# Table-based attention block followed by a top-two mixture-of-experts feed-forward layer

A Trainium2 kernel in raw Bass, and a series of changes to it. Each change is traced through the code, then its result is given.

The kernel first builds a table of attention outputs, `Htab`, for 256 token values and 64 blocks, and then runs `STEPS` = 8 steps of 1024 tokens each. In a step the tensor engine gathers rows with one-hot matmuls, runs the router and three expert layers per pair, and writes PSUM banks named `B_H`, `B_X`, `B_L1`, `B_L2` and `B_Y`. The scalar engine empties most of these banks, the vector engine ranks experts and applies gates in `gate2`, gpsimd computes part of the layer norm, and the sync queue sends gates through `gate_dram` into `WB` and `GG`. The expert layers of step `s` mostly run `LAG` = 2 iterations behind its router work, so iteration `i` handles `s = i - LAG`. Each engine has its own program, and only counting semaphores such as `l1_ps`, `h1_sb`, `l2_ps`, `h2_sb` and `gt_sb` order them.

## The inputs

The reference program's inputs, by name, type and shape:

~~~text
x: int32 [64, 128]
fside_BS_t: float32 [64, 128]
L0_tok_weight: float32 [64, 256]
L0_attn_Wq: float32 [64, 512]
L0_attn_Wk: float32 [64, 512]
L0_attn_Wv: float32 [64, 512]
L0_attn_Wo: float32 [512, 64]
L0_ffn_router_w1: float32 [64, 32]
L0_ffn_router_b1: float32 [32]
L0_ffn_router_w2: float32 [32, 6]
L0_ffn_router_b2: float32 [6]
L0_ffn_expert_w1: float32 [6, 64, 64]
L0_ffn_expert_b1: float32 [6, 64]
L0_ffn_expert_w2: float32 [6, 64, 64]
L0_ffn_expert_b2: float32 [6, 64]
L0_ffn_expert_w3: float32 [6, 64, 64]
L0_ffn_expert_b3: float32 [6, 64]
~~~

## The kernel

This version passes the check below. Parts that the changes do not touch are left out, as marked.

~~~python
from contextlib import ExitStack
import concourse.bass as bass
from concourse import mybir
F32 = mybir.dt.float32
F32R = mybir.dt.float32r
BF16 = mybir.dt.bfloat16
I32 = mybir.dt.int32
ALU = mybir.AluOpType
ACT = mybir.ActivationFunctionType
AX = mybir.AxisListType
P = 128
D = 64
HEADS = 8
NV = 256
VK = NV // P
NB = 64
S = 128
E = 6
PAIRS = E // 2
EPS = 1e-5
SCALE = float(D) ** 0.5
CG = 8
NG = NV // CG
FB = 16
NF = D // FB
UG = 8
UNITS = NF * NG // UG
UPF = NG // UG
GS_RING, G2_RING, BD_RING = 3, 4, 3
UH = UG // 2
NC = 16
BH = NB // 2
HEAD_ORDER = (0, 2, 4, 6, 1, 3, 5, 7)
T_BANKS = (2, 3, 4, 0)
BANK_ORDER = (0, 2, 1, 3)
QT = 4
TB = 8
STEPS = NB // TB
TOK = TB * S
HT = TOK // 2
RT = 15
LAG = 2
RING = 4
H_RING = 5
C_ID, C_IOTA, C_MASK, C_SEL, C_BM, C_TIE, C_CA, C_CB, C_END = (
    0, 128, 130, 138, 138 + 192, 334, 370, 370 + NC, 370 + 2 * NC)
A_BITS, B_BITS = 0x33, 0xCC
def home(r, m):
    return 4 * (m // 2) + 2 * r + m % 2
def build(nc, x_flat, x_t, consts, tab, wk, wqt, wvt, wo, rw1, rb1, rw2, rb2,
          w1, b1, w2, b2, w3, b3, out):
    vo_dram = nc.dram_tensor("vo_scratch", (NV, HEADS, D), F32, kind="Internal").ap()
    gate_dram = nc.dram_tensor("gate_scratch", (RING, E, TOK), F32, kind="Internal").ap()
    ids_dram = nc.dram_tensor("ids_scratch", (1, NB * S), BF16, kind="Internal").ap()
    with ExitStack() as ctx:
        def sem(name):
            return ctx.enter_context(nc.semaphore(name))
        def sb(name, shape, dt=F32, where=ctx):
            return where.enter_context(nc.sbuf_tensor(name, shape, dt))
        PS = ctx.enter_context(nc.psum_tensor("PS", [P, 8, 512], F32))
# ... lines 61 to 74 left out
        BB = sb("BB", [D, 2, D], F32R)
# ... lines 76 to 78 left out
        A = sb("A", [P, NG // 2, NV], F32, att)
        VOr = sb("VOr", [P, NG // 2, D], F32, att)
        BD = [sb(f"BD{i}", [P, UH, QT, FB], F32, att) for i in range(BD_RING)]
# ... lines 82 to 103 left out
        WVO = sb("WVO", [P, HEADS, D], F32, setup)
        VOs = sb("VOs", [P, VK, HEADS * D], F32, setup)
        kT = sb("kT", [P, 4, NV], F32, setup)
        TS = sb("TS", [P, NG, CG, HEADS], F32, setup)
# ... lines 108 to 113 left out
        OH = [sb(f"OH{i}", [P, VK, TOK], BF16) for i in range(2)]
# ... lines 115 to 121 left out
        RH = sb("RH", [P, TOK // 4])
# ... lines 123 to 125 left out
        ex, second, g1, both = (sb(n, [P, TB, E]) for n in ("ex", "second", "g1", "both"))
        gate = sb("gate", [P, TB, E])
        rt = sb("rt", [P, 8, TB])
        GT = [sb(f"GT{i}", [TB * E, P]) for i in range(2)]
        WB = [sb(f"WB{i}", [P, PAIRS, TOK]) for i in range(RING)]
        GG = [sb(f"GG{i}", [D, HT]) for i in range(RING)]
        GP = sb("GP", [D, HT], F32R)
        H1 = [sb(f"H1{q}", [P, TOK]) for q in range(PAIRS)]
        H2g = [sb(f"H2g{q}", [P, TOK]) for q in range(PAIRS)]
        OT = sb("OT", [P, HT])
        Y = [sb(f"Y{i}", [P, TB, D]) for i in range(2)]
# ... lines 137 to 151 left out
        x_ld = [sem(f"x_ld{i}") for i in range(2)]
        oh_b, h_ps, h_sb = sem("oh_b"), sem("h_ps"), sem("h_sb")
        rem_ok, mid_ok, lo_ok, cut_dve, cut_pool = (sem(n) for n in ("rem_ok", "mid_ok", "lo_ok", "cut_dve", "cut_pool"))
        ln_dve, ln_act, ln_pool = sem("ln_dve"), sem("ln_act"), sem("ln_pool")
        x_ps, x_sb, rh_ps, rh_sb = (sem(n) for n in ("x_ps", "x_sb", "rh_ps", "rh_sb"))
        rl_ps, rt_dve, ex_act, gate_ready, gt_ps, gt_sb = (sem(n) for n in (
            "rl_ps", "rt_dve", "ex_act", "gate_ready", "gt_ps", "gt_sb"))
        gate_st = [sem(f"gate_st{i}") for i in range(2)]
        wb_ld = [[sem(f"wb_ld{i}{q}") for q in range(PAIRS)] for i in range(RING)]
        gg_ld = [sem(f"gg_ld{i}") for i in range(RING)]
        gg_zero, gp_hi, gp_ready = sem("gg_zero"), sem("gp_hi"), sem("gp_ready")
        l1_ps, h1_sb, l2_ps, h2_sb, l3_ps, ot_sb, y_ps, y_sb = (sem(n) for n in (
            "l1_ps", "h1_sb", "l2_ps", "h2_sb", "l3_ps", "ot_sb", "y_ps", "y_sb"))
        y_st = [sem(f"y_st{i}") for i in range(2)]
        B_G, B_LG, B_O, B_OT = 0, 4, 4, 6
        B_H, B_X, B_L1, B_L2, B_Y = 0, 1, 3, 5, 7
        def x_load(eng, i):
            eng.dma_start(xb[i % 2][:], ids_dram[:, i * TOK:(i + 1) * TOK].broadcast_to([P, TOK]))\
               .then_inc(x_ld[i % 2], 16)
        def send_unit(eng, n):
            half = n // 2
            if half == 2 and n % 2 == 0:
                eng.wait_ge(cnt_ld, 32)
            if half >= G2_RING and n % 2 == 0:
                eng.wait_ge(o_ps, 4 * ((half - G2_RING) // 2 + 1))
            for m in BANK_ORDER:
# ... lines 178 to 181 left out
        def bank_sent(eng, n, m):
            eng.wait_ge(sent[n % GS_RING][m], 16 * (n // GS_RING + 1))
        def part_of(tab, i):
            return tab[:, :, i * TB:(i + 1) * TB, :].rearrange("p k b f -> p k (b f)")
        def upper(ap):
            return ap.bitcast(BF16).rearrange("p k b (f two) -> p k b f two", two=2)[:, :, :, :, 1]
        def last_of(ap, i):
            return ap[:, :, i * TB:(i + 1) * TB, (NF - 1) * FB:]
        def two_banks(b):
            return PS[:, b:b + 2, :].rearrange("p b n -> p (b n)")
        def l2_bank(q):
            return B_X if q == 2 else B_L2
        def contraction_after(n):
            fg, r = divmod(n, UPF)
            if fg == 0 or r < 2:
                return ()
            m = 4 * (fg - 1) + 2 * (r - 2)
            return (m, m + 1)
        def o_bank(m):
            return B_O + m % 2 if m < 4 * NF - 2 else B_G + m % 2
        def over(ap, n):
            return ap.unsqueeze(2).broadcast_to([ap.shape[0], ap.shape[1], n])
        def head_pair(ap, b):
            h = HEAD_ORDER[2 * b]
            return ap[:, :, :, h:h + 3:2].rearrange("p g c h -> p h g c")
        block = ctx.enter_context(nc.Block())
        @block.sync
        def _(sp):
# ... lines 210 to 239 left out
            x_load(sp, 3)
            for i in range(STEPS + LAG):
                if i < STEPS:
                    if i + 4 < STEPS:
                        sp.wait_ge(oh_b, VK * (i + 3))
                        x_load(sp, i + 4)
                    sp.wait_ge(gt_sb, i + 1)
                    if i >= RING:
                        for q in range(PAIRS):
                            sp.wait_ge(wb_ld[i % RING][q], 32 * (i // RING))
                        sp.wait_ge(gg_ld[i % RING], 128 * (i // RING))
                    sp.dma_start(gate_dram[i % RING].rearrange("e (t k) -> t e k", k=S),
                                 GT[i % 2][:]).then_inc(gate_st[i % 2], 16)
                    sp.wait_ge(gate_st[i % 2], 16 * (i // 2 + 1))
                    if i >= RING:
                        sp.wait_ge(h2_sb, PAIRS * (i - RING + 1))
                        sp.wait_ge(gp_ready, i - RING + 1)
                    for q in range(PAIRS):
                        for e in range(2):
                            src = gate_dram[i % RING][2 * q + e:2 * q + e + 1].broadcast_to([D, TOK])
# ... lines 260 to 262 left out
                    for w in range(2):
                        for u in range(2):
                            for z in range(2):
                                sp.dma_start(
                                    GG[i % RING][32 * w + 12 * u + 6 * z:32 * w + 12 * u + 6 * z + 6, :],
                                    gate_dram[i % RING][:, u * HT:(u + 1) * HT],
                                ).then_inc(gg_ld[i % RING], 16)
                if i >= LAG:
                    s = i - LAG
                    sp.wait_ge(y_sb, s + 1)
                    sp.dma_start(out[s * TB:(s + 1) * TB].rearrange("t p f -> p t f"),
                                 Y[s % 2][:]).then_inc(y_st[s % 2], 16)
            for i in range(2):
                sp.wait_ge(y_st[i], 16 * (STEPS // 2))
        @block.gpsimd
        def _(pool):
            pool.memset(mhalf[:], -0.5).then_inc(const_ready, 1)
            for u in range(2):
                pool.dma_start(W2s[u * D:(u + 1) * D].rearrange("h q e f -> h (q e) f"),
                               w2.rearrange("e h f -> h e f")).then_inc(ld_w2, 16)
            pool.wait_ge(ln0, 4)
            pool.tensor_scalar(lnt[:, 2, :], lnt[:, 1, :], 1.0 / D, EPS, ALU.mult, ALU.add).then_inc(ln0_pool, 1)
            pool.wait_ge(ln0_pool, 1)
            pool.wait_ge(const_ready, 1)
            pool.tensor_tensor(lnt[:, 3, :], lnt[:, 2, :], mhalf[:, 0:VK], ALU.pow).then_inc(ln0_pool, 1)
            for n in range(UNITS):
                send_unit(pool, n)
            pool.wait_ge(o_ps, NF * 4)
            pool.wait_ge(h_tab, NF * 4 * VK)
            for i in range(RING):
                pool.memset(GG[i][:], 0.0).then_inc(gg_zero, 1)
            def cut(i):
                pool.tensor_tensor(rem_s[1][:], last_of(Htab[:], i), last_of(upper(Htab[:]), i), ALU.subtract)\
                    .then_inc(cut_pool, 1)
                pool.wait_ge(cut_pool, 3 * i - 2)
                pool.tensor_copy(last_of(Hmid[:], i), rem_s[1][:]).then_inc(cut_pool, 1)
                pool.wait_ge(cut_pool, 3 * i - 1)
                pool.tensor_tensor(last_of(Hlo[:], i), rem_s[1][:], last_of(Hmid[:], i), ALU.subtract)\
                    .then_inc(cut_pool, 1)
            def normalise(i):
                pool.wait_ge(ln_dve, 4 * i + 3)
                pool.wait_ge(cut_pool, 3 * min(i + 1, STEPS - 1))
                if i - 2 >= LAG:
                    pool.wait_ge(gp_ready, i - 1 - LAG)
                pool.tensor_scalar(st[:, 2, :], st[:, 1, :], EPS, None, ALU.add).then_inc(ln_pool, 1)
                pool.wait_ge(ln_pool, 2 * i + 1)
                pool.tensor_tensor(st[:, 3, :], st[:, 2, :], mhalf[:], ALU.pow).then_inc(ln_pool, 1)
            pool.wait_ge(gg_zero, RING)
            cut(1)
            normalise(0)
            pool.wait_ge(ln_pool, 2)
            cut(2)
            for i in range(STEPS + LAG):
                s = i - LAG
                if i + 1 < STEPS:
                    normalise(i + 1)
                if s >= 0:
                    pool.wait_ge(gp_hi, s + 1)
                    if i + 1 < STEPS:
                        pool.wait_ge(ln_pool, 2 * (i + 2))
                    elif s >= 1:
                        pool.wait_ge(gp_ready, s)
                    pool.tensor_tensor(GP[32:D], GG[s % RING][32:D], GP[32:D].bitcast(F32), ALU.subtract)\
                        .then_inc(gp_ready, 1)
                if i + 3 < STEPS:
                    if s >= 0:
                        pool.wait_ge(gp_ready, s + 1)
                    else:
                        pool.wait_ge(ln_pool, 2 * (i + 2))
                    cut(i + 3)
        @block.scalar
        def _(act):
# ... lines 335 to 342 left out
            act.wait_ge(nT_ps, 1)
            act.activation(nT[:], PS[:, 6, 0:NV], ACT.Copy).then_inc(nT_sb, 1)
            act.wait_ge(wvo_ps, 1)
            for odd in range(2):
                act.activation(WVO[:, odd::2, :], PS[:, 5 + 2 * odd, 0:4 * D].rearrange("p (h o) -> p h o", o=D),
                               ACT.Copy).then_inc(wvo_sb, 1)
            for k in range(VK):
                act.wait_ge(vo_ps, k + 1)
                act.activation(VOs[:, k, :], PS[:, 6 + k, :], ACT.Copy).then_inc(vo_sb, 1)
            for b, n in ((0, 1), (1, 3)):
                act.wait_ge(t_ps, n)
                act.activation(head_pair(TS[:], b),
                               PS[:, T_BANKS[b], :].rearrange("p (h g c) -> p h g c", h=2, c=CG), ACT.Copy)\
                   .then_inc(t_act, 1)
            for r in range(UPF):
# ... lines 358 to 360 left out
            def o_evac(m):
                act.wait_ge(o_ps, m + 1)
                if m >= 2:
                    act.wait_ge(ot_ps, m - 1)
                act.activation(O1[m % 2][:], PS[:, o_bank(m), :], ACT.Relu).then_inc(o_sb, 1)
            def middle(q, k):
                act.wait_ge(rem_ok, VK * q + k + 1)
                act.activation(Hmid[:, k, :, q * FB:(q + 1) * FB], rem[:, k], ACT.Copy).then_inc(mid_ok, 1)
            for n in range(UNITS):
                for j in (0, 1):
                    if n >= GS_RING:
                        bank_sent(act, n - GS_RING, j)
                    act.wait_ge(g_ps, QT * n + BANK_ORDER.index(j) + 1)
                    act.activation(Gs[n % GS_RING][:, j, :], PS[:, B_G + j, :], ACT.Copy).then_inc(gs_act, 1)
                if n % UPF in (1, 2) and n > 2 * UPF:
                    middle(n // UPF - 2, n % UPF - 1)
                for m in contraction_after(n):
# ... lines 378 to 380 left out
            for m in range(4 * (NF - 1), 4 * NF):
                o_evac(m)
            def relu1(s, q):
                act.wait_ge(l1_ps, PAIRS * s + q + 1)
                if s >= 1:
                    act.wait_ge(l2_ps, PAIRS * (s - 1) + q + 1)
                for u in range(2):
                    ins = act.activation(H1[q][:, u * HT:(u + 1) * HT], PS[:, B_L1 + u, :], ACT.Relu,
                                         bias=b1_s[:, u, q:q + 1])
                ins.then_inc(h1_sb, 1)
            def take_h(i):
                act.wait_ge(h_ps, i + 1)
                if i >= H_RING:
                    act.wait_ge(y_sb, i - H_RING + 1)
                act.activation(H2[i % H_RING][:].rearrange("p t f -> p (t f)"), PS[:, B_H, :], ACT.Copy)\
                   .then_inc(h_sb, 1)
            def gates_hi(s):
                act.wait_ge(gg_ld[s % RING], 128 * (s // RING + 1))
                if s >= 1:
                    act.wait_ge(l3_ps, s)
                act.activation(GP[:], GG[s % RING][:], ACT.Copy).then_inc(gp_hi, 1)
            def squares(i):
                act.wait_ge(ln_dve, 4 * i + 2)
                act.activation(sq[:], xc[:], ACT.Square, scale=1.0 / SCALE).then_inc(ln_act, 1)
            def rows_out(i):
                act.wait_ge(x_ps, i + 1)
                if i >= RING:
                    act.wait_ge(l1_ps, PAIRS * (i - RING + 1))
                act.activation(X2[i % RING][:], PS[:, B_X, :], ACT.Copy).then_inc(x_sb, 1)
            act.wait_ge(ld_b, 48)
            act.wait_ge(ld_r, 64)
            take_h(0)
            squares(0)
            take_h(1)
            rows_out(0)
            for i in range(STEPS + LAG):
                a, b, s, ahead = i < STEPS, i >= LAG, i - LAG, i + 1 < STEPS
                if ahead:
                    squares(i + 1)
                if a:
                    act.wait_ge(rh_ps, i + 1)
                    if i >= 1:
                        act.wait_ge(rl_ps, i)
                    act.activation(RH[:], PS[:, B_X + 1, 0:TOK // 4], ACT.Relu, bias=rb1_s[:, 0:1]).then_inc(rh_sb, 1)
                if s > 0:
                    relu1(s, 1)
                if b:
                    gates_hi(s)
                if a:
                    act.wait_ge(rt_dve, RT * i + 4)
                    act.activation(ex[:], ex[:], ACT.Exp).then_inc(ex_act, 1)
                if b:
                    relu1(s, 2)
                if a:
                    act.wait_ge(rt_dve, RT * i + 11)
                    act.activation(rt[:, 5, :], rt[:, 4, :], ACT.Exp).then_inc(ex_act, 1)
                if s == -1:
                    relu1(0, 1)
                elif 0 <= s + 1 < STEPS:
                    relu1(s + 1, 0)
                if i + 2 < STEPS:
                    take_h(i + 2)
                if ahead:
                    rows_out(i + 1)
                if b:
                    act.wait_ge(l3_ps, s + 1)
                    act.activation(OT[:], PS[:, B_Y, :], ACT.Copy).then_inc(ot_sb, 1)
                if a:
                    act.wait_ge(gt_ps, i + 1)
                    if i >= 2:
                        act.wait_ge(gate_st[i % 2], 16 * (i // 2))
                    act.activation(GT[i % 2][:], PS[0:TB * E, B_H, 0:P], ACT.Copy).then_inc(gt_sb, 1)
                if i == 0:
                    relu1(0, 0)
        @block.tensor
        def _(pe):
            pe.wait_ge(ld_c, 16)
            pe.wait_ge(ln0, 6)
            for k in range(VK):
                ins = pe.transpose(PS[:, 6, k * P:(k + 1) * P], nn0[:, k].rearrange("p u d -> p (u d)"), ident)
            ins.then_inc(nT_ps, 1)
            pe.wait_ge(ld_v, 16)
            pe.wait_ge(ld_o, 16)
            for h in range(HEADS):
                rows = slice(D * (h % 2), D * (h % 2) + D)
                for u in range(2):
                    ins = pe.matmul(PS[u * D:(u + 1) * D, 5 + 2 * (h % 2), h // 2 * D:(h // 2 + 1) * D],
                                    wvt_s[rows, h // 2, :], wo_s[rows, h, :], start=True, stop=True,
                                    skip_group_check=True)
            ins.then_inc(wvo_ps, 1)
            pe.wait_ge(nT_sb, 1)
            pe.wait_ge(wvo_sb, 2)
# ... lines 473 to 507 left out
            def counts():
                pe.wait_ge(oh_ready, 2)
                pe.wait_ge(a_ready, 3)
                for b in range(BH):
                    for u in range(2):
                        ins = pe.matmul(PS[32 * u:32 * u + NC, 5, b * NC:(b + 1) * NC], OHa[:, u * BH + b, :],
                                        OHb[:, u * BH + b, :], start=True, stop=True)
                ins.then_inc(cnt_ps, 1)
            def bias():
                pe.wait_ge(sel_dve, 1)
                pe.wait_ge(ld_w3, 16)
                pe.wait_ge(a_ready, 4)
                for q in range(PAIRS):
                    ins = pe.matmul(PS[0:D, 6, 0:D], selb2[:, q, :], W3s[:, q, :], start=(q == 0), stop=(q == 2))
                ins.then_inc(bias_ps, 1)
            def unit(n):
# ... lines 524 to 527 left out
                for w in range(2):
                    for x in range(UH):
                        for i in BANK_ORDER:
                            if n >= 1 and w == 0 and x == 0:
                                pe.wait_ge(gs_dve if i >= 2 else gs_act, 2 * (n - 1) + i % 2 + 1)
                            rows = slice(32 * i, 32 * i + 32)
                            ins = pe.matmul(PS[32 * x:32 * x + 32, B_G + i, w * NV:(w + 1) * NV],
                                            BD[n % BD_RING][rows, x].rearrange("p c f -> p (c f)")[:, w::2],
                                            A[rows, r * UH + x, :], start=True, stop=True, skip_group_check=True)
                            if w == 1 and x == UH - 1:
                                ins.then_inc(g_ps, 1)
            def contract(m, halves):
# ... lines 540 to 543 left out
                for k in halves:
# ... lines 545 to 548 left out
                    if k == 0:
                        if m >= 4 * NF - 2:
                            pe.wait_ge(gs_act, 2 * UNITS)
                        elif m >= 2:
                            pe.wait_ge(o_sb, m - 1)
                    for u in range(2):
# ... lines 555 to 560 left out
            def turn(m):
                pe.wait_ge(o_sb, m + 1)
                if m >= 2:
                    pe.wait_ge(h_tab, VK * (m - 1))
                for x in range(4):
                    ins = pe.transpose(PS[:, B_OT + m % 2, x * P:(x + 1) * P], O1[m % 2][:, x * P:(x + 1) * P], ident)
                ins.then_inc(ot_ps, 1)
            for n in range(UNITS):
                unit(n)
                if n == 0:
                    counts()
                    bias()
                if n % UPF == 0 and n >= 2 * UPF:
                    turn(n - UPF - 1)
                for m in contraction_after(n):
# ... lines 576 to 578 left out
            turn(4 * (NF - 1) - 1)
            for m in range(4 * (NF - 1), 4 * NF):
                contract(m, (0,))
            for m in range(4 * (NF - 1), 4 * NF):
                contract(m, (1,))
                if m % 4:
                    turn(m - 1)
            turn(4 * NF - 1)
            def gather(i):
                pe.wait_ge(oh_b, VK * (i + 1))
                if i == 0:
                    pe.wait_ge(lo_ok, VK * (NF - 1))
                    pe.wait_ge(h_tab, NF * 4 * VK)
                    pe.wait_ge(cut_dve, 3)
                else:
                    pe.wait_ge(cut_pool, 3 * i)
                if i >= 1:
                    pe.wait_ge(h_sb, i)
                if i >= 3:
                    pe.wait_ge(gt_sb, i - 2)
                high = upper(Htab[:])[:, :, i * TB:(i + 1) * TB].rearrange("p k b f -> p k (b f)")
                parts = (high, part_of(Hmid, i), part_of(Hlo, i))
                for t in range(TB):
                    for k in range(VK):
                        for x, part in enumerate(parts):
                            ins = pe.matmul(PS[:, B_H, t * D:(t + 1) * D], OH[i % 2][:, k, t * S:(t + 1) * S],
                                            part[:, k, t * D:(t + 1) * D], start=(k == 0 and x == 0),
                                            stop=(k == 1 and x == 2))
                ins.then_inc(h_ps, 1)
            def turn_rows(i):
                pe.wait_ge(ln_dve, 4 * i + 4)
                if i > LAG:
                    pe.wait_ge(h2_sb, PAIRS * (i - LAG))
                for j in range(TB // 2):
                    ins = pe.transpose(PS[:, B_X, j * P:(j + 1) * P], nrm[:, j].rearrange("p u d -> p (u d)"), ident)
                ins.then_inc(x_ps, 1)
            def hidden(i):
                pe.wait_ge(x_sb, i + 1)
                if i == 0:
                    pe.wait_ge(ld_r, 64)
                if i >= 1:
                    pe.wait_ge(rh_sb, i)
                for j in range(4):
                    rows = slice(j // 2 * D, j // 2 * D + D)
                    ins = pe.matmul(PS[32 * j:32 * j + 32, B_X + 1, 0:TOK // 4], R1[rows, :],
                                    X2[i % RING][rows, j % 2 * (HT // 2):(j % 2 + 1) * (HT // 2)],
                                    start=True, stop=True, skip_group_check=True)
                ins.then_inc(rh_ps, 1)
            def router(i):
                pe.wait_ge(rh_sb, i + 1)
                if i > LAG:
                    pe.wait_ge(y_sb, i - LAG)
                elif i >= 1:
                    pe.wait_ge(rt_dve, RT * (i - 1) + 1)
                for c in range(2):
                    ins = pe.matmul(PS[:, B_Y, c * 4 * E:(c + 1) * 4 * E], RH[:, c * P:(c + 1) * P], R2[:],
                                    start=True, stop=True)
                ins.then_inc(rl_ps, 1)
            def turn_gates(i):
                pe.wait_ge(gate_ready, i + 1)
                if i >= 1:
                    pe.wait_ge(gt_sb, i)
                pe.wait_ge(h_sb, min(i + 3, STEPS))
                pe.transpose(PS[0:TB * E, B_H, 0:P], gate[:].rearrange("p t e -> p (t e)"), ident)\
                  .then_inc(gt_ps, 1)
            def layer1(s, q):
                if PAIRS * s + q >= 1:
                    pe.wait_ge(h1_sb, PAIRS * s + q)
                if s == 0 and q == 0:
                    pe.wait_ge(ld_w1, 16)
                for u in range(2):
                    rows = slice(u * D, (u + 1) * D)
                    ins = pe.matmul(PS[:, B_L1 + u, :], W1s[rows, q * P:(q + 1) * P], X2[s % RING][rows, :],
                                    start=True, stop=True)
                ins.then_inc(l1_ps, 1)
            def layer2(s, q):
                pe.wait_ge(h1_sb, PAIRS * s + q + 1)
                if s == 0 and q == 0:
                    pe.wait_ge(ld_w2, 32)
                if q == 2:
                    pe.wait_ge(rh_sb, min(s + LAG + 1, STEPS))
                elif PAIRS * s + q >= 1:
                    pe.wait_ge(h2_sb, PAIRS * s + q)
                for u, e in ((0, 0), (0, 1), (1, 1), (1, 0)):
                    rows = slice((u ^ e) * D, (u ^ e) * D + D)
                    ins = pe.matmul(PS[e * D:(e + 1) * D, l2_bank(q) + u, :], W2s[rows, q, e, :],
                                    H1[q][rows, u * HT:(u + 1) * HT], start=True, stop=True, skip_group_check=True)
                ins.then_inc(l2_ps, 1)
            def layer3(s, q):
                pe.wait_ge(h2_sb, PAIRS * s + q + 1)
                if q == 0:
                    if s >= 1:
                        pe.wait_ge(y_sb, s)
                    if s + LAG < STEPS:
                        pe.wait_ge(rt_dve, RT * (s + LAG) + 1)
                for u in range(2):
                    ins = pe.matmul(PS[u * D:(u + 1) * D, B_Y, :], W3s[:, q, :], H2g[q][:, u * HT:(u + 1) * HT],
                                    start=(q == 0), stop=False, skip_group_check=True)
                if q == PAIRS - 1:
                    pe.wait_ge(gp_ready, s + 1)
                    ins = pe.matmul(PS[:, B_Y, :], BB[:].rearrange("p u o -> p (u o)"), GP[:], start=False, stop=True,
                                    skip_group_check=True)
                    ins.then_inc(l3_ps, 1)
            def turn_out(s):
                pe.wait_ge(ot_sb, s + 1)
                for j in range(4):
                    ins = pe.transpose(PS[:, B_Y, j * P:(j + 1) * P], OT[:, j * P:(j + 1) * P], ident)
                ins.then_inc(y_ps, 1)
            gather(0)
            gather(1)
            turn_rows(0)
            hidden(0)
            for i in range(STEPS + LAG):
                a, b, s, ahead = i < STEPS, i >= LAG, i - LAG, i + 1 < STEPS
                if s > 0:
                    layer1(s, 1)
                    layer2(s, 0)
                if a:
                    router(i)
                if s == -1:
                    layer1(0, 1)
                    layer2(0, 0)
                if i + 2 < STEPS:
                    gather(i + 2)
                if b:
                    layer1(s, 2)
                    layer2(s, 1)
                    layer3(s, 0)
                    layer2(s, 2)
                if 0 < s + 1 < STEPS:
                    layer1(s + 1, 0)
                if b:
                    layer3(s, 1)
                if ahead:
                    turn_rows(i + 1)
                if b:
                    layer3(s, 2)
                if a:
                    turn_gates(i)
                if ahead:
                    hidden(i + 1)
                if i == 0:
                    layer1(0, 0)
                if b:
                    turn_out(s)
        @block.vector
        def _(dve):
            dve.wait_ge(ld_tab, 16)
            dve.tensor_reduce(lnt[:, 0, :], table[:], AX.X, ALU.add).then_inc(ln0, 1)
            dve.wait_ge(ln0, 1)
            dve.scalar_tensor_tensor(out=xc0[:], in0=lnt[:, 0, :].unsqueeze(2).broadcast_to([P, VK, D]),
                                     scalar=-1.0 / D, in1=table[:], op0=ALU.mult, op1=ALU.add).then_inc(ln0, 1)
            dve.wait_ge(ln0, 2)
            dve.tensor_tensor(sq0[:], xc0[:], xc0[:], ALU.mult).then_inc(ln0, 1)
            dve.wait_ge(ln0, 3)
            dve.tensor_reduce(lnt[:, 1, :], sq0[:], AX.X, ALU.add).then_inc(ln0, 1)
            dve.wait_ge(ld_c, 16)
            dve.wait_ge(ld_x, 16)
            dve.tensor_scalar(xa[:], xt_i[:], A_BITS, None, ALU.bitwise_and).then_inc(x_bits, 1)
            dve.tensor_scalar(xc_[:], xt_i[:], B_BITS, None, ALU.bitwise_and).then_inc(x_bits, 1)
            for n, (oh, bits, at) in enumerate(((OHa, xa, C_CA), (OHb, xc_, C_CB))):
# ... lines 740 to 749 left out
            dve.wait_ge(ld_b, 48)
            for q in range(PAIRS):
                ins = dve.tensor_scalar(selb2[:, q, :], cst[:, C_SEL + q * D:C_SEL + (q + 1) * D], b2_s[:, q:q + 1],
                                        None, ALU.mult)
# ... lines 754 to 762 left out
            def bd(n):
                fg, r = divmod(n, UPF)
                if fg == 0 and r % 2 == 0:
                    dve.wait_ge(vo_ld[r // 2], 32)
                if n >= BD_RING:
                    dve.wait_ge(g_ps, QT * (n - BD_RING + 1))
                vo = VOr[:, r * UH:(r + 1) * UH, fg * FB:(fg + 1) * FB]
                dve.tensor_tensor(BD[n % BD_RING][:], vo.unsqueeze(2).broadcast_to([P, UH, QT, FB]),
                                  cst[:, C_MASK:C_MASK + QT].unsqueeze(1).unsqueeze(3).broadcast_to([P, UH, QT, FB]),
                                  ALU.mult).then_inc(bd_ready, 1)
            def counts_out():
                dve.wait_ge(cnt_ps, 1)
                for u in range(2):
                    dve.tensor_copy(cnt_l[32 * u:32 * u + NC],
                                    PS[32 * u:32 * u + NC, 5, :].rearrange("a (b n) -> a n b", n=NC)).then_inc(cnt_sb, 1)
            def table_rows(m):
                fg, j = divmod(m, 4)
                dve.wait_ge(ot_ps, m + 1)
                for k in range(VK):
                    o = Htab[:, k].rearrange("p b (f2 u f) -> p f2 u f b", u=2, f=FB // 2)[:, fg, :, 2 * j:2 * j + 2, :]
                    e = table[:, k].rearrange("p (f2 u f) -> p f2 u f", u=2, f=FB // 2)[:, fg, :, 2 * j:2 * j + 2]
                    src = PS[:, B_OT + m % 2, :].rearrange("p (f k u b) -> p k u f b", k=VK, u=2, b=NB)[:, k]
                    dve.tensor_tensor(o, src, e.unsqueeze(3).broadcast_to([P, 2, 2, NB]), ALU.add).then_inc(h_tab, 1)
# ... lines 786 to 803 left out
            def remainder(q, k):
                f = slice(q * FB, (q + 1) * FB)
                dve.wait_ge(h_tab, VK * 4 * (q + 1))
                if q >= 1:
                    dve.wait_ge(lo_ok, VK * (q - 1) + k + 1)
                dve.tensor_tensor(rem[:, k], Htab[:, k, :, f], upper(Htab[:])[:, k, :, f], ALU.subtract)\
                   .then_inc(rem_ok, 1)
            def low(q, k):
                f = slice(q * FB, (q + 1) * FB)
                dve.wait_ge(mid_ok, VK * q + k + 1)
                dve.tensor_tensor(Hlo[:, k, :, f], rem[:, k], Hmid[:, k, :, f], ALU.subtract).then_inc(lo_ok, 1)
            bd(0)
            bd(1)
            for n in range(UNITS):
# ... lines 818 to 826 left out
                mixture_weights(n)
                if n % UPF == 0 and n >= 2 * UPF:
                    table_rows(n - UPF - 1)
                if n >= 2 * UPF:
# ... lines 831 to 837 left out
            def one_hot_ids(i):
                dve.wait_ge(x_ld[i % 2], 16 * (i // 2 + 1))
                if i >= 2:
                    dve.wait_ge(h_ps, i - 1)
                for k in range(VK):
                    dve.tensor_scalar(OH[i % 2][:, k, :], xb[i % 2][:], cst[:, C_IOTA + k:C_IOTA + k + 1], None,
                                      ALU.is_equal).then_inc(oh_b, 1)
# ... lines 845 to 853 left out
            def cut():
                dve.wait_ge(h_tab, NF * 4 * VK)
                dve.tensor_tensor(rem_s[0][:], last_of(Htab[:], 0), last_of(upper(Htab[:]), 0), ALU.subtract)\
                   .then_inc(cut_dve, 1)
                dve.wait_ge(cut_dve, 1)
                dve.tensor_copy(last_of(Hmid[:], 0), rem_s[0][:]).then_inc(cut_dve, 1)
                dve.wait_ge(cut_dve, 2)
                dve.tensor_tensor(last_of(Hlo[:], 0), rem_s[0][:], last_of(Hmid[:], 0), ALU.subtract)\
                   .then_inc(cut_dve, 1)
            def centre(i):
                dve.wait_ge(h_sb, i + 1)
                dve.tensor_reduce(st[:, 0, :], H2[i % H_RING][:], AX.X, ALU.add).then_inc(ln_dve, 1)
                dve.wait_ge(ln_dve, 4 * i + 1)
                dve.scalar_tensor_tensor(out=xc[:], in0=over(st[:, 0, :], D), scalar=-1.0 / D,
                                         in1=H2[i % H_RING][:], op0=ALU.mult, op1=ALU.add).then_inc(ln_dve, 1)
            def variance(i):
                dve.wait_ge(ln_act, i + 1)
                dve.tensor_reduce(st[:, 1, :], sq[:], AX.X, ALU.add).then_inc(ln_dve, 1)
            def normalise(i):
                dve.wait_ge(ln_pool, 2 * i + 2)
                if i >= 1:
                    dve.wait_ge(x_ps, i)
                dve.tensor_tensor(nrm[:].rearrange("p j u d -> p u j d"), xc[:].rearrange("p (u j) d -> p u j d", u=2),
                                  over(st[:, 3, :], D).rearrange("p (u j) d -> p u j d", u=2), ALU.mult)\
                   .then_inc(ln_dve, 1)
            def gate2(s, q):
                dve.wait_ge(l2_ps, PAIRS * s + q + 1)
                dve.wait_ge(wb_ld[s % RING][q], 32 * (s // RING + 1))
                if s >= 1 and q == 0:
                    dve.wait_ge(l3_ps, s)
                dve.scalar_tensor_tensor(out=H2g[q][:], in0=two_banks(l2_bank(q)), scalar=nb2_s[:, q:q + 1],
                                         in1=WB[s % RING][:, q, :], op0=ALU.max, op1=ALU.mult).then_inc(h2_sb, 1)
            def count_it(ins):
                ins.then_inc(rt_dve, 1)
            def then(ins, n):
                ins.then_inc(rt_dve, 1)
                dve.wait_ge(rt_dve, n)
            def rank_experts(i):
                n = RT * i
                dve.wait_ge(rl_ps, i + 1)
                then(dve.tensor_tensor(lg[:].rearrange("p (j c) e -> p j c e", c=2),
                                       PS[:, B_Y, 0:TB * E].rearrange("p (c j e) -> p j c e", c=2, e=E),
                                       rb2_s[:].unsqueeze(1).unsqueeze(1).broadcast_to([P, TB // 2, 2, E]),
                                       ALU.add), n + 1)
                count_it(dve.tensor_reduce(rt[:, 0, :], lg[:], AX.X, ALU.max))
                then(dve.tensor_tensor(lead[:], lg[:].unsqueeze(2).broadcast_to([P, TB, E, E]),
                                       lg[:].unsqueeze(3).broadcast_to([P, TB, E, E]), ALU.subtract), n + 3)
                count_it(dve.tensor_tensor(ex[:], lg[:], over(rt[:, 0, :], E), ALU.subtract))
                then(dve.tensor_tensor(beats[:], lead[:],
                                       cst[:, C_TIE:C_TIE + E * E].rearrange("p (e f) -> p e f", f=E).unsqueeze(1)
                                       .broadcast_to([P, TB, E, E]), ALU.is_ge), n + 5)
                count_it(dve.tensor_reduce(rank[:], beats[:], AX.X, ALU.add))
# ... lines 906 to 916 left out
            def gates(i):
                n = RT * i
                dve.wait_ge(ex_act, 2 * i + 2)
                count_it(dve.scalar_tensor_tensor(out=g1[:], in0=rank[:], scalar=1.0, in1=over(rt[:, 5, :], E),
                                                  op0=ALU.is_equal, op1=ALU.mult))
                then(dve.tensor_scalar(rt[:, 6, :], rt[:, 5, :], 1.0, None, ALU.add), n + 13)
                count_it(dve.reciprocal(rt[:, 7, :], rt[:, 6, :]))
                then(dve.scalar_tensor_tensor(out=both[:], in0=rank[:], scalar=0.0, in1=g1[:],
                                              op0=ALU.is_equal, op1=ALU.add), n + 15)
                if i >= 1:
                    dve.wait_ge(gt_ps, i)
                dve.tensor_tensor(gate[:], both[:], over(rt[:, 7, :], E), ALU.mult).then_inc(gate_ready, 1)
            def result(s):
                dve.wait_ge(y_ps, s + 1)
                if s >= 2:
                    dve.wait_ge(y_st[s % 2], 16 * (s // 2))
                dve.tensor_tensor(Y[s % 2][:].rearrange("p (u j) o -> p u j o", u=2),
                                  PS[:, B_Y, :].rearrange("p (j u o) -> p u j o", u=2, o=D),
                                  H2[s % H_RING][:].rearrange("p (u j) o -> p u j o", u=2), ALU.add).then_inc(y_sb, 1)
            cut()
            dve.wait_ge(sel_dve, 2)
            centre(0)
            variance(0)
            normalise(0)
            one_hot_ids(2)
            centre(1)
            for i in range(STEPS + LAG):
                a, b, s, ahead = i < STEPS, i >= LAG, i - LAG, i + 1 < STEPS
                if ahead:
                    variance(i + 1)
                if s > 0:
                    gate2(s, 0)
                if b and ahead:
                    normalise(i + 1)
                if a:
                    rank_experts(i)
                if b:
                    gate2(s, 1)
                if a:
                    two_best(i)
                if b:
                    gate2(s, 2)
                else:
                    normalise(i + 1)
                if a:
                    gates(i)
                if s == -1:
                    gate2(0, 0)
                if i + 2 < STEPS:
                    centre(i + 2)
                if i + 3 < STEPS:
                    one_hot_ids(i + 3)
                if b:
                    result(s)
_NAMES = ("x_flat", "x_t", "consts", "tab", "wk", "wqt", "wvt", "wo", "rw1", "rb1", "rw2", "rb2",
          "w1", "b1", "w2", "b2", "w3", "b3")
def shape_constants():
    import numpy as np
    c = np.zeros((P, C_END), np.float32)
    p = np.arange(P)
    c[:, C_ID:C_ID + P] = np.eye(P)
    for k in range(VK):
        c[:, C_IOTA + k] = p + k * P
    c[p, C_MASK + (p // HEADS) % QT] = 1
    for w in range(2):
        for u in range(2):
# ... lines 983 to 998 left out
def kernel(x, fside_BS_t, L0_tok_weight, L0_attn_Wq, L0_attn_Wk, L0_attn_Wv, L0_attn_Wo,
# ... lines 1000 to 1019 left out
    arrays = {
# ... lines 1021 to 1028 left out
        "rw1": np.tile(np.asarray(L0_ffn_router_w1), (2, 1)),
        "rb1": np.tile(np.asarray(L0_ffn_router_b1), 4).reshape(P, 1),
        "rw2": rw2,
        "rb2": np.asarray(L0_ffn_router_b2).reshape(1, E),
        "w1": np.concatenate([w1, w1[:, swapped]]).reshape(P, E * D),
        "b1": np.stack([b1.reshape(PAIRS, P), b1[swapped].reshape(PAIRS, P)]).transpose(2, 0, 1),
        "w2": np.asarray(L0_ffn_expert_w2),
        "b2": np.asarray(L0_ffn_expert_b2).reshape(PAIRS, P).T,
        "w3": np.asarray(L0_ffn_expert_w3).reshape(E * D, D),
        "b3": b3_rows,
# ... lines 1039 to 1041 left out
    for name in _NAMES:
        arrays[name] = np.ascontiguousarray(arrays[name])
        args.append(nc.dram_tensor(name, arrays[name].shape, mybir.dt.from_np(arrays[name].dtype),
                                   kind="ExternalInput").ap())
    out = nc.dram_tensor("h_out", (NB, S, D), F32, kind="ExternalOutput").ap()
# ... lines 1047 to 1050 left out
~~~

## The check

Each version is built for the chip and then run in the instruction-level simulator with its race detector on. The run must end, and the outputs must be finite and agree with the reference within bounds. A version can fail by a data race (a PSUM bank conflict among them), a semaphore race, a deadlock, NaN or inf, wrong values, a read of memory that it has not written, or a refusal by the build. The simulator fills memory that was never written with NaN and refuses most reads of bytes that still belong to an earlier tile.

## Change 1, to the kernel above

~~~diff
--- before.py
+++ after.py
@@ -422,9 +422,8 @@
                     if i >= 1:
                         act.wait_ge(rl_ps, i)
                     act.activation(RH[:], PS[:, B_X + 1, 0:TOK // 4], ACT.Relu, bias=rb1_s[:, 0:1]).then_inc(rh_sb, 1)
-                if s > 0:
+                if b:
                     relu1(s, 1)
-                if b:
                     gates_hi(s)
                 if a:
                     act.wait_ge(rt_dve, RT * i + 4)
@@ -434,9 +433,7 @@
                 if a:
                     act.wait_ge(rt_dve, RT * i + 11)
                     act.activation(rt[:, 5, :], rt[:, 4, :], ACT.Exp).then_inc(ex_act, 1)
-                if s == -1:
-                    relu1(0, 1)
-                elif 0 <= s + 1 < STEPS:
+                if 0 <= s + 1 < STEPS:
                     relu1(s + 1, 0)
                 if i + 2 < STEPS:
                     take_h(i + 2)
@@ -449,9 +446,7 @@
                     act.wait_ge(gt_ps, i + 1)
                     if i >= 2:
                         act.wait_ge(gate_st[i % 2], 16 * (i // 2))
-                    act.activation(GT[i % 2][:], PS[0:TB * E, B_H, 0:P], ACT.Copy).then_inc(gt_sb, 1)
-                if i == 0:
-                    relu1(0, 0)
+                    act.activation(GT[i % 2][:], PS[0:TB * E, B_L2, 0:P], ACT.Copy).then_inc(gt_sb, 1)
         @block.tensor
         def _(pe):
             pe.wait_ge(ld_c, 16)
@@ -594,8 +589,6 @@
                     pe.wait_ge(cut_pool, 3 * i)
                 if i >= 1:
                     pe.wait_ge(h_sb, i)
-                if i >= 3:
-                    pe.wait_ge(gt_sb, i - 2)
                 high = upper(Htab[:])[:, :, i * TB:(i + 1) * TB].rearrange("p k b f -> p k (b f)")
                 parts = (high, part_of(Hmid, i), part_of(Hlo, i))
                 for t in range(TB):
@@ -638,8 +631,9 @@
                 pe.wait_ge(gate_ready, i + 1)
                 if i >= 1:
                     pe.wait_ge(gt_sb, i)
-                pe.wait_ge(h_sb, min(i + 3, STEPS))
-                pe.transpose(PS[0:TB * E, B_H, 0:P], gate[:].rearrange("p t e -> p (t e)"), ident)\
+                if i >= LAG:
+                    pe.wait_ge(h2_sb, PAIRS * (i - LAG + 1))
+                pe.transpose(PS[0:TB * E, B_L2, 0:P], gate[:].rearrange("p t e -> p (t e)"), ident)\
                   .then_inc(gt_ps, 1)
             def layer1(s, q):
                 if PAIRS * s + q >= 1:
@@ -655,6 +649,8 @@
                 pe.wait_ge(h1_sb, PAIRS * s + q + 1)
                 if s == 0 and q == 0:
                     pe.wait_ge(ld_w2, 32)
+                if q == 0:
+                    pe.wait_ge(gt_sb, min(s + LAG, STEPS))
                 if q == 2:
                     pe.wait_ge(rh_sb, min(s + LAG + 1, STEPS))
                 elif PAIRS * s + q >= 1:
@@ -690,14 +686,11 @@
             hidden(0)
             for i in range(STEPS + LAG):
                 a, b, s, ahead = i < STEPS, i >= LAG, i - LAG, i + 1 < STEPS
-                if s > 0:
+                if b:
                     layer1(s, 1)
                     layer2(s, 0)
                 if a:
                     router(i)
-                if s == -1:
-                    layer1(0, 1)
-                    layer2(0, 0)
                 if i + 2 < STEPS:
                     gather(i + 2)
                 if b:
@@ -705,7 +698,7 @@
                     layer2(s, 1)
                     layer3(s, 0)
                     layer2(s, 2)
-                if 0 < s + 1 < STEPS:
+                if 0 <= s + 1 < STEPS:
                     layer1(s + 1, 0)
                 if b:
                     layer3(s, 1)
@@ -717,8 +710,6 @@
                     turn_gates(i)
                 if ahead:
                     hidden(i + 1)
-                if i == 0:
-                    layer1(0, 0)
                 if b:
                     turn_out(s)
         @block.vector
@@ -944,10 +935,10 @@
                 a, b, s, ahead = i < STEPS, i >= LAG, i - LAG, i + 1 < STEPS
                 if ahead:
                     variance(i + 1)
-                if s > 0:
+                if b:
                     gate2(s, 0)
-                if b and ahead:
-                    normalise(i + 1)
+                    if ahead:
+                        normalise(i + 1)
                 if a:
                     rank_experts(i)
                 if b:
@@ -960,8 +951,6 @@
                     normalise(i + 1)
                 if a:
                     gates(i)
-                if s == -1:
-                    gate2(0, 0)
                 if i + 2 < STEPS:
                     centre(i + 2)
                 if i + 3 < STEPS:
~~~

This change moves the gate transpose from bank `B_H` to `B_L2` with new waits, and drops the early issue of step 0's `layer1`, `relu1`, `layer2` and `gate2`. Two things are to be checked: whether `h2_sb` and `gt_sb` order every alternation of `turn_gates` and `layer2` on `B_L2`, and whether the engines' step 0 calls keep matching orders and counts that all waits can meet.

In iteration `i` the tensor engine issues `layer2(s, 0)` and `layer2(s, 1)` on `B_L2`, then `turn_gates(i)`, which awaits `h2_sb` at 3(s + 1). That count contains the increments of `gate2(s, 0)` and `gate2(s, 1)`, which read `layer2`'s results there, and `gate2(s, 2)` precedes `gates(i)` on the vector engine, so it arrives. In the other direction, the last transpose before `layer2(s, 0)` belongs to step min(s + 1, 7). Its copy into `GT` raises `gt_sb` to exactly `min(s + LAG, STEPS)`. `layer2(s, 1)` awaits `h2_sb` at 3s + 1. Every alternation is ordered, and `B_H`, now left to `gather` and `take_h`, keeps its `h_sb` wait in `gather`.

`layer1(0, 0)` and `relu1(0, 0)` now fall in iteration 1. Iteration 2 has pairs (0, 1), (0, 2), (1, 0) on both engines, so `l1_ps` and `h1_sb` values 1 to 4 name the same pairs. `layer1(0, 1)` needs `h1_sb` 1, from iteration 1, and `layer1(0, 2)` needs 2, from `relu1(0, 1)`. `layer2(0, 0)` needs `gt_sb` 2, raised as iteration 1 ends. `layer2(0, 1)` needs `gate2(0, 0)`, behind only `variance(3)` in its iteration, and that awaits `squares(3)`, the scalar engine's first work there. No wait closes a circle.

Verdict: it passes the check.

Result: the version passed the check.

## Change 2, to the kernel above

~~~diff
--- before.py
+++ after.py
@@ -422,9 +422,8 @@
                     if i >= 1:
                         act.wait_ge(rl_ps, i)
                     act.activation(RH[:], PS[:, B_X + 1, 0:TOK // 4], ACT.Relu, bias=rb1_s[:, 0:1]).then_inc(rh_sb, 1)
-                if s > 0:
+                if b:
                     relu1(s, 1)
-                if b:
                     gates_hi(s)
                 if a:
                     act.wait_ge(rt_dve, RT * i + 4)
~~~

This change makes the scalar engine call `relu1(s, 1)` in its first position whenever `b` holds, so also for `s == 0`. Two things are to be checked: whether the increments of `h1_sb` match one for one the `layer1` results that `layer1` and `layer2` await, and whether each `relu1` reads the `B_L1` banks while they hold the expert pair it names.

The scalar engine still calls `relu1(0, 1)` under `if s == -1:` in iteration 1, raising `h1_sb` to 2. In iteration 2, `b` holds with s = 0, so `relu1(0, 1)` runs again ahead of `gates_hi(0)` and raises it to 3. The tensor engine issues `layer1(0, 1)` once. Count 3 was the mark of `relu1(0, 2)`; `layer2(0, 2)` awaits 3 and could now read `H1[2]` before it is written.

An earlier clash lies on the `B_L1` banks. The repeated `relu1(0, 1)` awaits `l1_ps` 2, already met in iteration 1, and reads both banks. In iteration 2 the tensor engine runs `router(2)`, `gather(4)`, then `layer1(0, 2)`, which awaits `h1_sb` 2, already given by the first `relu1(0, 1)`. Its newest tie to the scalar engine is `rh_sb` 3 in `router(2)`, raised by the activation into `RH` just ahead of the repeat. So `layer1(0, 2)` may write the first bank during the repeat's read, or before it, so that pair 2's product is read as pair 1's. `layer1(0, 2)` is issued before `layer2(0, 2)`, so this unordered pair is met first.

Verdict: it fails with a data race.

Result: the version failed with a data race.

~~~text
PsumBankConflict: PSUM bank conflict (core 0): PE WRITE(PS) and the earlier Activation READ(PS) both use PSUM bank 3, partitions 0-31, and nothing orders them: the earlier instruction is Activation instruction #98 and engine PE is only synchronized with Activation instructions through #97. Two engines may not access one 2048-byte PSUM bank within the same 32-partition quadrant at the same time, reads included and whether or not their bytes overlap (here partitions 0-127 on Activation and 0-127 on PE): the bank is one single-ported RAM per partition and the hardware does not arbitrate. On trn2 the NEFF runs to completion and NRT reports TRAINIUM_NC_ERROR_TYPE_PSUM_COLLISION (NRT_EXEC_COMPLETED_WITH_ERR, code 1004), a colliding read can return corrupted data and a colliding Activation or DVE write is mostly dropped; measured for every pairing of a PE write, an Activation read or write and a DVE read or write in one block, clean across quadrants and across banks. Order the two with a semaphore wait, or put them on different banks. (neuron-cc's scheduler fences such pairs, in a pass concourse does not run; Tile serializes the accesses to each PSUM bank.)
[cut]
~~~

## Change 3, to the kernel above

~~~diff
--- before.py
+++ after.py
@@ -638,8 +638,9 @@
                 pe.wait_ge(gate_ready, i + 1)
                 if i >= 1:
                     pe.wait_ge(gt_sb, i)
-                pe.wait_ge(h_sb, min(i + 3, STEPS))
-                pe.transpose(PS[0:TB * E, B_H, 0:P], gate[:].rearrange("p t e -> p (t e)"), ident)\
+                if i >= LAG:
+                    pe.wait_ge(h2_sb, PAIRS * (i - LAG + 1))
+                pe.transpose(PS[0:TB * E, B_X + 1, HT // 2:HT // 2 + P], gate[:].rearrange("p t e -> p (t e)"), ident)\
                   .then_inc(gt_ps, 1)
             def layer1(s, q):
                 if PAIRS * s + q >= 1:
~~~

This change makes `turn_gates` write its transpose to the upper columns of bank `B_X + 1` and replaces its `h_sb` wait with one on `h2_sb`. Two things are to be checked: whether earlier reads of bank `B_X + 1` are finished when the transpose writes it, and whether the scalar engine's copy into `GT` reads the place where the transpose puts the gates.

In the steps, bank `B_X + 1` has two readers: the activation into `RH`, on columns 0 to 255, and `gate2(s, 2)`, through `two_banks(l2_bank(q))`. `router(i)` has awaited `rh_sb` at i + 1 earlier in the same iteration of the tensor engine, so the first read is over. From `i >= LAG`, `turn_gates(i)` awaits `h2_sb` at 3(i - 1), which includes `gate2(s, 2)`. The transpose then writes partitions 0 to 47, columns 256 to 383, with no earlier read outstanding.

The scalar engine's copy is unchanged: it takes `PS[0:TB * E, B_H, 0:P]` into `GT[i % 2]`. After `gt_ps` reaches i + 1, `B_H` holds what `gather` last wrote there: step i + 2's rows, or step 7's for the last two steps. `take_h` reads the same rows. The read is ordered: `turn_gates(i)` follows that gather, and `gather(i + 3)` awaits `gt_sb` at i + 1. So `GT` receives finite token rows, and no printed line reads columns 256 to 383 as gates. These rows pass through `gate_dram` into `WB` and `GG`, and `gate2` multiplies by them, so the expert sums carry wrong weights.

Verdict: it gives wrong values.

Result: the version gave wrong values.

~~~text
output 0 (64, 128, 64): relative error 3.746e-01 (under 2e-2 is asked for); farthest at (32, 102, 45): -1.4854077100753784 for 0.5645467042922974
~~~

## Change 4, to the kernel above

~~~diff
--- before.py
+++ after.py
@@ -594,8 +594,6 @@
                     pe.wait_ge(cut_pool, 3 * i)
                 if i >= 1:
                     pe.wait_ge(h_sb, i)
-                if i >= 3:
-                    pe.wait_ge(gt_sb, i - 2)
                 high = upper(Htab[:])[:, :, i * TB:(i + 1) * TB].rearrange("p k b f -> p k (b f)")
                 parts = (high, part_of(Hmid, i), part_of(Hlo, i))
                 for t in range(TB):
~~~

This change removes from `gather(i)` the wait on `gt_sb` that applied from `i` equal to 3. Two things are to be checked: whether the copy of step `i - 3`'s gates from `B_H` into `GT` is complete before `gather(i)` writes that bank, and whether `take_h(i - 1)` has finished reading `B_H` by then.

`turn_gates(i - 3)` writes `B_H` in iteration i - 3, and the scalar engine copies it into `GT` near the end of its own iteration i - 3. `gather(i)` is issued in tensor iteration i - 2, after `router(i - 2)`, whose `pe.wait_ge(rh_sb, i + 1)` asks there for i - 1. That increment belongs to the activation into `RH` of scalar iteration i - 2, which stands after the copy in that engine's program. The Trainium skill's page on TensorE states that the scalar engine is strict FIFO, so `rh_sb` at i - 1 also covers the copy. For i = 3, `router(1)` awaits 2, raised in iteration 1, while step 0's copy is in iteration 0. The calls concerned are `gather(3)` to `gather(7)`, and `router(1)` to `router(5)` all exist. The copy is complete before the bank is written.

`gather(i)` keeps `pe.wait_ge(h_sb, i)`. Each `take_h` adds 1, in step order from 0, so `h_sb` at i requires the increment of `take_h(i - 1)` on its own completion. Both scalar reads of `B_H` precede the next gather.

Verdict: it passes the check.

Result: the version passed the check.
